# A change to a kernel

A Trainium2 kernel in raw Bass. Each change is traced through the code before it is run; then its result is given, and at the end why.

## The inputs

The reference program's inputs, by name, type and shape:

~~~text
L0_attn_hidden_states: float32 [4, 256, 512]
L0_attn_Wq: float32 [4096, 512]
L0_attn_bq: float32 [4096]
L0_attn_Wk: float32 [1024, 512]
L0_attn_bk: float32 [1024]
L0_attn_Wv: float32 [1024, 512]
L0_attn_bv: float32 [1024]
L0_attn_Wo: float32 [512, 4096]
L0_attn_M: float32 [8, 128, 128]
L0_attn_z: float32 [8, 128]
L0_ffn_W_base: float32 [512, 512]
L0_ffn_b_base: float32 [512]
L0_ffn_W_router: float32 [8, 512]
L0_ffn_A: float32 [8, 16, 512]
L0_ffn_B: float32 [8, 512, 16]
L1_attn_in_proj_w: float32 [18560, 512]
L1_attn_conv_w: float32 [10240, 1, 4]
L1_attn_conv_b: float32 [10240]
L1_attn_dt_bias: float32 [128]
L1_attn_A_log: float32 [128]
L1_attn_D: float32 [128]
L1_attn_norm_w: float32 [8192]
L1_attn_out_proj_w: float32 [512, 8192]
L1_ffn_W_up: float32 [512, 512]
L1_ffn_gate_w: float32 [4, 512]
L1_ffn_expert_bias: float32 [4]
L1_ffn_lora_A: float32 [4, 8, 512]
L1_ffn_lora_B: float32 [4, 512, 8]
~~~

## The kernel

This version passes the check below. Parts that the changes do not touch are left out, as marked.

~~~python
import concourse.bass as bass
import numpy as np
from concourse import mybir
from contextlib import ExitStack
F32 = mybir.dt.float32
F32R = mybir.dt.float32r
ALU = mybir.AluOpType
ACT = mybir.ActivationFunctionType
AX = mybir.AxisListType
P = 128
TOKENS, DIM = 1024, 512
NT = TOKENS // P
# ... lines 13 to 16 left out
AH, AG = 8, 4
DEN_EPS = 1e-6
SH, SP_, SG = 128, 64, 8
GH = SH // SG
UH = GH // 2
CT = UH * SP_ // P
# ... lines 23 to 25 left out
TAPS = 4
# ... lines 27 to 30 left out
STEPS = 2 * NT
ORDER = [14, 10, 11, 15, 12, 13, 16, 17, 6, 0, 1, 7, 2, 3, 4, 5, 8, 9]
LEAD = 8
# ... lines 34 to 36 left out
def taken(nc, sems, name):
    sems.append(nc.alloc_semaphore(name))
    return sems[-1]
def mixer_kernel(nc, x_in, wq, bq, wo, mt, z, ffn0, ffn1, w_in, w_dt, par, dt_bias, a_log, w_out, out):
    sems = []
    with ExitStack() as ctx:
        def sb(name, shape, dt=F32):
            return ctx.enter_context(nc.sbuf_tensor(name, shape, dt))
# ... lines 45 to 48 left out
        bank = ctx.enter_context(nc.psum_tensor("bank", [P, 8, HALF], F32))
        ident = sb("ident", [P, P])
# ... lines 51 to 55 left out
        ssm_norm = Norm(nc, ctx, sems, "pn", x, ident, bank, xn=xdt)
        with ExitStack() as inner:
# ... lines 58 to 62 left out
            front_block(nc, front_sems, x, xh, xl, ident, bank, x_in, wq, bq, wo, mt, z, w, ssm_norm, w_bufs, w_in, w_sems)
        nc.clear_and_free_semaphores(front_sems)
        with ExitStack() as inner:
            ssm_block(nc, inner, sems, cleared, w_sems, ssm_norm, x_saved, ident, bank, x, xh, xl, xdt, w_bufs, w_in, w_dt, par, dt_bias,
                      a_log, w_out, ncs_dram, ecs_dram, units_dram, ffn1, out)
class Norm:
    def __init__(self, nc, ctx, sems, tag, x, ident, bank, xn=None):
        self.x, self.ident, self.bank = x, ident, bank
        def sb(name, shape, dt=F32):
            return ctx.enter_context(nc.sbuf_tensor(f"{tag}_{name}", shape, dt))
        def sem(name):
            return taken(nc, sems, (f"{tag}_{name}"))
        self.xn = sb("xn", [P, 2, DIM]) if xn is None else xn
        self.stats = sb("stats", [P, NT, 6])
        self.mv = sb("mv", [P, NT, 2])
        self.small = sb("small", [P, 6, NT])
        self.var_ready = sem("var_ready")
        self.sd_ready = sem("sd_ready")
        self.xn_ready = sem("xn_ready")
        self.turned = sem("turned")
        self.hi_ready = sem("hi_ready")
        self.lo_ready = sem("lo_ready")
# ... lines 85 to 87 left out
def rsqrt_vector(nc, dve, link, small, sd_ready, waits=1):
    dve.wait_ge(sd_ready, waits)
    link(nc.vector.reciprocal(small[:, 2, :], small[:, 1, :]))
    link(nc.vector.tensor_tensor(small[:, 3, :], small[:, 2, :], small[:, 2, :], ALU.mult))
# ... lines 92 to 97 stand in the diff
def three_pass(nc, out, ah, al, bh, bl, first, last):
    nc.tensor.matmul(out, ah, bh, start=first, stop=False)
    nc.tensor.matmul(out, ah, bl, start=False, stop=False)
    return nc.tensor.matmul(out, al, bh, start=False, stop=last)
def front_block(nc, sems, x, xh, xl, ident, bank, x_in, wq, bq, wo, mt, z, w, next_norm, w_bufs,
                w_in, w_sems):
    with ExitStack() as ctx:
        def sb(name, shape, dt=F32):
            return ctx.enter_context(nc.sbuf_tensor("a_" + name, shape, dt))
        def sem(name):
            return taken(nc, sems, ("a_" + name))
        n = Norm(nc, ctx, sems, "a", x, ident, bank, xn=sb("xn", [P, NT // 2, DIM]))
        en = Norm(nc, ctx, sems, "e0n", x, ident, bank, xn=n.xn)
        HT = NT // 2
# ... lines 112 to 179 left out
        hw_ready = sem("hw_ready")
        hw_turned = sem("hw_turned")
        hwt_hi = sem("hwt_hi")
# ... lines 183 to 188 stand in the diff
        def mo_bank(h):
            return 4 if h == 0 else 3
        def out_bank(h, t):
# ... lines 192 to 202 left out
        with nc.Block() as block:
            @block.sync
            def _(sp):
# ... lines 206 to 221 left out
                sp.sem_inc(in_hi, LEAD)
                sp.sem_inc(in_split, LEAD)
                sp.sem_inc(in_loaded[0], 16)
                sp.sem_inc(in_loaded[1], 16)
# ... lines 226 to 228 left out
            def _(pool):
                nc.gpsimd.memset(ident[:], 1.0).then_inc(zeroed, 1)
# ... lines 231 to 272 left out
                pool.wait_ge(en.xn_ready, HT)
# ... lines 274 to 276 left out
                pool.wait_ge(en.xn_ready, NT)
# ... lines 278 to 285 left out
            def _(act):
# ... lines 287 to 292 left out
                def root(n, hf):
                    tiles = slice(hf * HT, (hf + 1) * HT)
                    act.wait_ge(n.var_ready, hf + 1)
                    nc.scalar.activation(n.small[:, 1, tiles], n.small[:, 0, tiles], ACT.Sqrt).then_inc(n.sd_ready, 1)
                def high(n, t, first):
                    act.wait_ge(n.turned, t + 1)
# ... lines 299 to 309 left out
                def elu_parts(h, hf):
# ... lines 311 to 315 left out
                    nc.scalar.activation(expq[:, cols], q, ACT.Relu, bias=bq_neg[:, h:h + 1],
                                         scale=-1.0).then_inc(act_chain, 1)
                    act.wait_ge(act_chain, n_half)
                    nc.scalar.activation(expq[:, cols], expq[:, cols], ACT.Exp, scale=-1.0)
                    nc.scalar.activation(reluq[:, cols], q, ACT.Relu, bias=bq_sb[:, h:h + 1]).then_inc(q_read, 1)
# ... lines 321 to 352 left out
                def scale_out(t):
# ... lines 354 to 357 left out
                    nc.scalar.activation(scaled_slot(t), bank[:, out_bank(AH - 1, t), :], ACT.Copy,
                                         scale=rden[:, (AH - 1) % 2, t:t + 1]).then_inc(scaled, 1)
# ... lines 360 to 362 left out
                def exponential(hf):
                    tiles = slice(hf * HT, (hf + 1) * HT)
                    act.wait_ge(logits_ready, hf + 1)
                    nc.scalar.activation(sel[:, 0, tiles, :], sel[:, 0, tiles, :], ACT.Exp).then_inc(probs_ready, 1)
# ... lines 367 to 372 stand in the diff
                act.wait_ge(in_hi, LEAD)
                scale_out(4)
                scale_out(5)
                root(en, 0)
                scale_out(6)
                scale_out(7)
                for t in range(HT):
                    high(en, t, turn_bank(t))
# ... lines 381 to 385 left out
                root(en, 1)
                high_of_hw(0)
                high(en, 4, turn_bank(4))
                high(en, 5, turn_bank(5))
                in_high(LEAD, 1)
                in_high(LEAD + 1, 2)
                read_a(4)
                high(en, 6, turn_bank(6))
                read_a(5)
                high(en, 7, turn_bank(7))
# ... lines 396 to 401 stand in the diff
                high(next_norm, 2, next_bank(2))
                high_of_hw(1)
                high(next_norm, 3, next_bank(3))
                nc.scalar.activation(eps[:], ident[:, 0:1], ACT.Sqrt)
            @block.vector
            def _(dve):
                count = [0]
                def link(ins):
                    count[0] += 1
                    ins.then_inc(chain, 1)
                    dve.wait_ge(chain, count[0])
# ... lines 413 to 425 left out
                def scale(n, hf):
                    tiles = slice(hf * HT, (hf + 1) * HT)
                    rsqrt_vector(nc, dve, link, n.small[:, :, tiles], n.sd_ready, hf + 1)
                    link(nc.vector.scalar_tensor_tensor(out=n.small[:, 4, tiles], in0=n.mv[:, tiles, 0], scalar=-1.0,
                                                        in1=n.small[:, 5, tiles], op0=ALU.mult, op1=ALU.mult))
                def normalise(n, t):
                    if t >= HT:
                        dve.wait_ge(n.turned, t - HT + 1)
                    nc.vector.tensor_scalar(n.xn[:, t % HT, :], x[:, t, :], n.small[:, 5, t:t + 1],
                                            n.small[:, 4, t:t + 1], ALU.mult, ALU.add).then_inc(n.xn_ready, 1)
                def low(n, t, first):
                    dve.wait_ge(n.hi_ready, t + 1)
                    cols = slice(t * P, (t + 1) * P)
                    nc.vector.tensor_tensor(xl[:, :, cols], bank[:, first, :].rearrange("p (k c) -> p k c", k=KT),
                                            f(xh[:, :, cols]), ALU.subtract).then_inc(n.lo_ready, 1)
# ... lines 441 to 461 left out
                def add_out(h, t):
                    dve.wait_ge(out_done, h * NT + t + 1)
                    first, den = out_bank(h, t), rden[:, h % 2, t:t + 1]
                    if h >= FUSED:
                        nc.vector.scalar_tensor_tensor(
                            out=x[:, t, :], in0=bank[:, first, :], scalar=den,
                            in1=x[:, t, :], op0=ALU.mult, op1=ALU.add).then_inc(added, 1)
                    else:
                        link(nc.vector.tensor_scalar(den, bank[:, first, ZC + h:ZC + h + 1], DEN_EPS, None, ALU.add))
                        link(nc.vector.reciprocal(den, den))
                        halves = x[:, t, :].rearrange("p (a c) -> p a c", a=2)
                        nc.vector.scalar_tensor_tensor(
                            out=halves, in0=bank[:, first:first + 2, 0:ZC], scalar=den,
                            in1=halves, op0=ALU.mult, op1=ALU.add).then_inc(added, 1)
                for i in range(1, AH + 2):
# ... lines 477 to 491 left out
                    if i <= AH:
                        h = i - 1
                        if h >= FUSED:
# ... lines 495 to 499 left out
                            nc.vector.reciprocal(rden[:, h % 2, :], rden[:, h % 2, :]).then_inc(rden_ready, 1)
# ... lines 501 to 548 left out
                def add_mixed(t):
                    dve.wait_ge(mixed_done, t + 1)
                    dve.wait_ge(biased, t + 1)
# ... lines 552 to 557 stand in the diff
                    nc.vector.tensor_scalar(n.xn[:, t, :], x[:, t, :], next_norm.small[:, 5, t:t + 1],
                                            next_norm.small[:, 4, t:t + 1], ALU.mult, ALU.add).then_inc(next_norm.xn_ready, 1)
                link(last)
                variances(en, 0)
                scale(en, 0)
                for t in range(HT):
                    normalise(en, t)
                for t in range(HT):
                    low(en, t, turn_bank(t))
                for t in range(HT, NT):
                    add_low_part(t - HT)
                    dve.wait_ge(pool_added, t - HT + 1)
                    last = en.statistics(nc, t)
# ... lines 571 to 573 left out
                variances(en, 1)
                scale(en, 1)
                normalise(en, 4)
                normalise(en, 5)
                low_of_hw(0)
                normalise(en, 6)
                normalise(en, 7)
                low(en, 4, turn_bank(4))
                low(en, 5, turn_bank(5))
                add_mixed(0)
                add_mixed(1)
# ... lines 585 to 599 stand in the diff
                low(next_norm, 1, next_bank(1))
                low_of_hw(1)
                low(next_norm, 2, next_bank(2))
                add_mixed(4)
                low(next_norm, 3, next_bank(3))
                for t in range(HT + 1, NT):
                    add_mixed(t)
            @block.tensor
            def _(pe):
                def turn_norm(t):
                    pe.wait_ge(n.xn_ready, t + 1)
                    if t >= HT:
                        pe.wait_ge(n.lo_ready, t - HT + 1)
# ... lines 613 to 615 left out
                    last.then_inc(n.turned, 1)
# ... lines 617 to 652 left out
                for hf in range(2):
                    for t in range(hf * HT, (hf + 1) * HT):
                        turn_norm(t)
                    pe.wait_ge(n.lo_ready, (hf + 1) * HT)
# ... lines 657 to 692 left out
                def turn_again(t):
                    pe.wait_ge(en.xn_ready, t + 1)
                    if t == 0:
                        pe.wait_ge(rden_ready, 2)
# ... lines 697 to 703 stand in the diff
                    last.then_inc(en.turned, 1)
                def products(t):
                    pe.wait_ge(en.lo_ready, t + 1)
# ... lines 707 to 712 left out
                    tok = slice(t * P, (t + 1) * P)
# ... lines 714 to 719 left out
                def base(t):
                    if t == 0:
                        pe.wait_ge(w.w_lo, 3)
                    if t < 2:
                        pe.wait_ge(en.lo_ready, t + 3)
# ... lines 725 to 728 left out
                    tok = slice(t * P, (t + 1) * P)
# ... lines 730 to 732 left out
                def turn_hw(hf):
                    pe.wait_ge(hw_ready, (hf + 1) * HT)
                    pe.wait_ge(a_read, 4 if hf == 0 else 8)
                    for q in range(HT):
                        last = nc.tensor.transpose(bank[0:ER, 3, q * P:(q + 1) * P], hw[:, hf * HT + q, :], ident[:])
                    last.then_inc(hw_turned, 1)
                def low_rank(t):
                    hf, cols = t // HT, slice(t % HT * P, (t % HT + 1) * P)
                    pe.wait_ge(hwt_ready, hf + 1)
# ... lines 742 to 748 stand in the diff
                        pe.wait_ge(a_read, NT - 1)
                    if t == 3:
                        pe.wait_ge(next_norm.lo_ready, 1)
                    for k in range(KT):
# ... lines 753 to 759 stand in the diff
                    products(t)
                base(0)
                base(1)
# ... lines 763 to 786 left out
                pe.wait_ge(next_norm.lo_ready, HT)
                pe.wait_ge(in_split, LEAD + 1)
                project_half(nc, bank, in_h, in_l, xh, xl, LEAD, 0)
class ExpertWeights:
    def __init__(self, nc, ctx, sems, tag, w_base, w_a, w_router, w_b, bias, experts, rank):
        self.nc, self.sources = nc, (w_base, w_a, w_router, w_b, bias)
        self.experts, self.ER = experts, experts * rank
        def sb(name, shape, dt=F32):
            return ctx.enter_context(nc.sbuf_tensor(f"{tag}_{name}", shape, dt))
# ... lines 796 to 799 left out
        self.bias = sb("bias", [P, bias.shape[-1]])
# ... lines 801 to 803 left out
    def load(self, sp):
        w_base, w_a, w_router, w_b, bias = self.sources
# ... lines 806 to 809 left out
        sp.dma_start(self.bias[:], bias.to_broadcast([P, bias.shape[-1]])).then_inc(self.loaded, 16)
# ... lines 811 to 829 left out
        last = three_pass(nc, bank[:, 2 * (j % 2) + hf, :], w_h[:, j % 2, k, :], w_l[:, j % 2, k, :],
                          xh[:, k, cols], xl[:, k, cols], k == 0, k == KT - 1)
    return last
def ssm_block(nc, ctx, sems, cleared, w_sems, n, x_saved, ident, bank, acc, xh, xl, xdt, w_bufs, w_in, w_dt, par, dt_bias, a_log, w_out,
              ncs_dram, ecs_dram, units_dram, ffn, out):
    def sb(name, shape, dt=F32):
        return ctx.enter_context(nc.sbuf_tensor("m_" + name, shape, dt))
    def sem(name):
        return taken(nc, sems, ("m_" + name))
# ... lines 839 to 850 left out
    z_h = sb("z_h", [P, 2, CT, P], F32R)
# ... lines 852 to 858 left out
    z_l = sb("z_l", [P, 2, CT, P], F32R)
    wo_raw = sb("wo_raw", [P, WO_BUFS, DIM])
    wo_h = sb("wo_h", [P, CT, DIM], F32R)
    wo_l = sb("wo_l", [P, CT, DIM], F32R)
# ... lines 863 to 869 left out
    bias = sb("bias", [P, 1])
# ... lines 871 to 899 left out
    xn = wo_raw
    spare = w_raw[:].rearrange("p a k c -> p (a k c)")
# ... lines 902 to 910 left out
    csmall = small_part(6 * NT).rearrange("p (i t) -> p i t", i=6)
# ... lines 912 to 955 left out
    gate_done = sem("gate_done")
# ... lines 957 to 980 left out
    acc_added = sem("acc_added")
# ... lines 982 to 990 left out
    csd_ready = sem("csd_ready")
# ... lines 992 to 997 left out
    xn_ready = sem("xn_ready")
# ... lines 999 to 1027 left out
    def at(g, s):
        return g * STEPS + (s + 1 + STEPS)
# ... lines 1030 to 1035 left out
    def gate_at(g, m):
        return g * GATES + ((m // TILES) * GATES + gate_index[m % TILES] + 1 + GATES)
# ... lines 1038 to 1043 left out
    def behind(kind, s):
        return kind != "lead" and (s >= 0 or kind != "first")
# ... lines 1046 to 1053 left out
    def made_in(kind, s):
        if not own(kind):
            return []
        if not paired(kind, s):
            return [s]
# ... lines 1059 to 1064 stand in the diff
        return g + s // STEPS, s % STEPS
    def has_tile(kind, m):
        return kind != "last" if m >= LEAD else kind != "lead"
# ... lines 1068 to 1080 left out
    LAST = SG - 1
    HT = NT // 2
# ... lines 1083 to 1098 left out
    with nc.Block() as block:
        @block.sync
        def _(sp):
            sp.wait_ge(cleared, 1)
            sp.dma_start(dt_raw, w_dt.rearrange("p k h -> p (k h)")).then_inc(dt_loaded, 16)
            for counted in (clamped, decay_ready, mt_ready, x_turned, xdt_ready, diag_done, y_ready, sq_ready,
                            sq_summed, z_ready, zh_ready, zl_ready, out_done, acc_added):
                sp.sem_inc(counted, STEPS)
            for counted in (xdd_ready, off_done, off_ready):
                sp.sem_inc(counted, STEPS // 2)
            for counted in (first_tap, conv_done, silu_done):
                sp.sem_inc(counted, LEAD_CONVS)
            sp.sem_inc(gate_done, LEAD_GATES)
            sp.sem_inc(proj_done, LEAD)
# ... lines 1113 to 1132 left out
            def load_experts():
                sp.wait_ge(z_ready, at(LAST, NT - 1))
                sp.wait_ge(w_split, tile_at(LAST, LEAD - 1))
# ... lines 1136 to 1138 left out
                for part in range(3):
                    sp.dma_start(b_raw[part * ER:(part + 1) * ER, :], w_b).then_inc(ew_loaded, 16)
                sp.dma_start(bias_sb, e_bias.to_broadcast([P, E_N])).then_inc(ew_loaded, 16)
            def load_residual():
                sp.wait_ge(x_stored, 16)
                sp.wait_ge(z_ready, at(LAST, NT - 1))
# ... lines 1145 to 1147 left out
            sp.dma_start(bias[:], dt_bias).then_inc(bias_loaded, 16)
            sp.dma_start(alog[:], a_log).then_inc(bias_loaded, 16)
            sp.dma_start(par_all[:], par).then_inc(par_loaded, 16)
            sp.dma_start(x_saved, acc[:]).then_inc(x_stored, 16)
# ... lines 1152 to 1174 left out
            def step(g, s, kind):
# ... lines 1176 to 1188 left out
                for m in EARLY[s] + LATE[s]:
                    if has_tile(kind, m) and has_tile(kind, m + 5):
                        sp.wait_ge(w_split, tile_at(g, m + 2))
                        sp.sem_inc(load_begun, 1)
# ... lines 1193 to 1201 left out
            for t in range(NT):
                sp.wait_ge(added, t + 1)
                sp.dma_start(out[t], acc[:, t, :]).then_inc(stored, 16)
            sp.wait_ge(stored, 16 * NT)
        @block.gpsimd
        def _(pool):
# ... lines 1208 to 1214 left out
            def prepare(s):
                if s == STEPS - 1:
                    pool.wait_ge(units_stored, 16)
                    pool.wait_ge(unit_loaded[0], 16)
                    nc.gpsimd.memset(acc[:], 0.0).then_inc(acc_zeroed, 1)
# ... lines 1220 to 1245 left out
            def step(g, s, kind):
# ... lines 1247 to 1258 left out
                if kind == "last" and s == NT:
                    pool.wait_ge(z_ready, at(LAST, NT - 1))
                    pool.wait_ge(w_split, tile_at(LAST, LEAD - 1))
# ... lines 1262 to 1277 left out
            def add_residual(t):
                pool.wait_ge(xs_loaded[0], 16)
                pool.wait_ge(scaled, t - 1)
                nc.gpsimd.tensor_tensor(acc[:, t, :], acc[:, t, :], xs[:, t, :], ALU.add).then_inc(residual_added, 1)
            run(step, prepare)
            pool.wait_ge(xn_ready, HT)
            pool.wait_ge(ew_hi, 4)
            pool.wait_ge(sq_summed, at(LAST, STEPS - 1))
# ... lines 1286 to 1289 left out
        def _(act):
# ... lines 1291 to 1293 left out
            def evict(g, m):
                act.wait_ge(proj_done, tile_at(g, m))
                n = m % TILES
                src, dst = both(m).rearrange("p a c -> p (a c)"), place(m)
                free = NT - 1 if n >= LEAD else -1
                if is_conv[n]:
                    act.wait_ge(conv_par_ready, g + (2 if n >= LEAD else 1))
                    act.wait_ge(z_ready if ORDER[n] < 2 else y_ready, at(g, free))
                    w = conv_par(m)
                    nc.scalar.activation(dst, src, ACT.Identity, bias=par_conv[:, w + TAPS:w + TAPS + 1],
                                         scale=par_conv[:, w + TAPS - 1:w + TAPS]).then_inc(first_tap, 1)
                else:
                    if ORDER[n] in (8, 9):
                        act.wait_ge(cb_last_done, g + m // TILES + 2)
                        act.wait_ge(cb_across_done, g + m // TILES + 2)
                    else:
                        act.wait_ge(z_ready, at(g, free))
                    nc.scalar.activation(dst, src, ACT.Silu).then_inc(gate_done, 1)
# ... lines 1312 to 1314 left out
            def decay(g, s):
# ... lines 1316 to 1319 left out
                for h in range(UH):
                    own_row = unit[:, half, NT * UH + t * UH + h:NT * UH + t * UH + h + 1]
                    last = nc.scalar.activation(mt[:, s % ROW_BUFS, h, :], mt[:, s % ROW_BUFS, h, :], ACT.Relu,
                                                bias=own_row)
# ... lines 1324 to 1326 left out
                nc.scalar.activation(slot, slot, ACT.Exp, scale=-1.0).then_inc(decay_ready, 1)
            def wo_high(g, half, k):
# ... lines 1329 to 1332 left out
                nc.scalar.activation(wo_h[:, k, :], wo_raw[:, k % WO_BUFS, :], ACT.Identity,
                                     scale=par_dn[:, nw:nw + 1]).then_inc(wo_hi, 1)
# ... lines 1335 to 1337 left out
            nc.scalar.activation(n.small[:, 1, tiles], n.small[:, 0, tiles], ACT.Sqrt).then_inc(n.sd_ready, 1)
            act.wait_ge(dt_loaded, 16)
            nc.scalar.activation(dt_h, dt_raw.rearrange("p (k h) -> p k h", k=KT), ACT.Copy).then_inc(dt_hi, 1)
            for t in range(HT, NT):
                act.wait_ge(n.turned, t + 1)
# ... lines 1343 to 1345 left out
            def prepare(s):
                if s == NT:
                    act.wait_ge(bias_loaded, 32)
                    nc.scalar.activation(a_pos[:], alog[:], ACT.Exp).then_inc(a_ready, 1)
                    for hf in range(2):
                        cols = slice(hf * HALF, (hf + 1) * HALF)
                        act.wait_ge(dt_mm, hf + 1)
                        nc.scalar.activation(abs_exp[:, cols], bank[:, 4 + hf, :], ACT.Abs,
                                             bias=bias[:, 0:1]).then_inc(abs_ready, 1)
                        act.wait_ge(abs_ready, hf + 1)
                        nc.scalar.activation(abs_exp[:, cols], abs_exp[:, cols], ACT.Exp, scale=-1.0).then_inc(e_ready, 1)
                        nc.scalar.activation(positive[:, cols], bank[:, 4 + hf, :], ACT.Relu,
                                             bias=bias[:, 0:1]).then_inc(positive_ready, 1)
                if s == 13:
                    act.wait_ge(ncs_ready, 1)
                    v = ncs.rearrange("p (b c s) -> p b c s", b=SEQS, c=CHUNKS)
                    nc.scalar.activation(ecs[:], v[:, :, 1, :], ACT.Exp, scale=-1.0)
                    for b in range(SEQS):
                        last = nc.scalar.activation(end[:, b, :], v[:, b, 0, :], ACT.Exp, bias=neg_last[:, b:b + 1])
                    last.then_inc(exps_ready, 1)
            def square_and_high(g, s):
# ... lines 1367 to 1369 left out
                act.wait_ge(z_ready, at(g, s))
                act.wait_ge(out_done, at(g, s - 2))
                nc.scalar.activation(z_h[:, s % 2, :, :], zg[:], ACT.Copy).then_inc(zh_ready, 1)
# ... lines 1373 to 1379 stand in the diff
                if kind == "lead" and s == NT + 2:
                    act.wait_ge(ratio_ready, 1)
                    nc.scalar.activation(square, abs_exp, ACT.Square).then_inc(square_ready, 1)
                    act.wait_ge(square_ready, 1)
                    nc.scalar.activation(series, square, ACT.Copy, scale=1.0 / 13.0).then_inc(square_ready, 1)
# ... lines 1385 to 1389 left out
                if ahead(kind, s + 2) and not (kind == "lead" and s == STEPS - 1):
# ... lines 1391 to 1398 left out
                if kind == "lead" and s == STEPS - 1:
# ... lines 1400 to 1402 left out
                        square_and_high(g, made)
                for m in EARLY[s]:
# ... lines 1405 to 1410 stand in the diff
                        evict(g, m)
                        w_high(g, m + 2)
# ... lines 1413 to 1415 left out
                for m in LATE[s]:
                    if has_tile(kind, m):
                        silu(g, m)
                if kind == "last" and s == NT + 1:
                    act.wait_ge(ew_loaded, 112)
                    act.wait_ge(proj_done, tile_at(LAST, LEAD - 1))
# ... lines 1422 to 1427 left out
                if kind == "last" and s == STEPS - 2:
                    act.wait_ge(crs_ready, 1)
                    for t in (2, 3):
                        nc.scalar.activation(acc[:, t, :], acc[:, t, :], ACT.Identity,
                                             scale=csmall[:, 5, t:t + 1]).then_inc(scaled, 1)
            def root_of_sums(hf):
                act.wait_ge(cvar_ready, hf + 1)
                tiles = slice(hf * HT, (hf + 1) * HT)
                nc.scalar.activation(csmall[:, 1, tiles], csmall[:, 0, tiles], ACT.Sqrt).then_inc(csd_ready, 1)
            def root_of_variance(hf):
                act.wait_ge(nvar_ready, hf + 1)
                tiles = slice(hf * HT, (hf + 1) * HT)
                nc.scalar.activation(n.small[:, 1, tiles], n.small[:, 0, tiles], ACT.Sqrt).then_inc(nsd_ready, 1)
            def high(t):
                act.wait_ge(y_ready, at(LAST, STEPS - 1))
# ... lines 1443 to 1445 left out
            def normalise_by_act(t):
                act.wait_ge(scale_ready, 1)
                act.wait_ge(xn_turned, t - HT + 1)
                nc.scalar.activation(xn[:, t % HT, :], acc[:, t, :], ACT.Identity, bias=n.small[:, 4, t:t + 1],
                                     scale=n.small[:, 5, t:t + 1]).then_inc(xn_by_act, 1)
# ... lines 1451 to 1458 left out
            def lora_high(hf):
                act.wait_ge(hw_turned, hf + 1)
                act.wait_ge(out_done, at(LAST, STEPS - 1))
# ... lines 1462 to 1483 left out
        def _(dve):
            count = [0]
            def link(ins):
                count[0] += 1
                ins.then_inc(chain, 1)
                dve.wait_ge(chain, count[0])
# ... lines 1490 to 1501 left out
            nc.vector.tensor_scalar(n.small[:, 0, tiles], n.mv[:, tiles, 1], LN_EPS, None, ALU.add).then_inc(n.var_ready, 1)
# ... lines 1503 to 1505 left out
            for t in range(HT, NT):
                nc.vector.tensor_scalar(norm_x(t), acc[:, t, :], n.small[:, 5, t:t + 1], n.small[:, 4, t:t + 1],
                                        ALU.mult, ALU.add).then_inc(n.xn_ready, 1)
            dve.wait_ge(cleared, 1)
            for t in range(HT, NT):
# ... lines 1511 to 1516 left out
                nc.vector.tensor_tensor(xl[:, :, cols], bank[:, norm_bank(t), :].rearrange("p (k c) -> p k c", k=KT),
                                        f(xh[:, :, cols]), ALU.subtract).then_inc(n.lo_ready, 1)
# ... lines 1519 to 1593 left out
                        ins.then_inc(tap_chain, 1)
                        dve.wait_ge(tap_chain, (conv_at(g, m) - LEAD_CONVS - 1) * (TAPS - 2) + back)
                ins.then_inc(conv_done, 1)
# ... lines 1597 to 1603 stand in the diff
                half, t = divmod(s, NT)
                dve.wait_ge(unit_loaded[half], (g + 1) * 16)
                dve.wait_ge(x_turned, at(g, s))
# ... lines 1607 to 1612 left out
            def wo_low(g, half, k):
                dve.wait_ge(wo_hi, wo_at(g, half, k))
                nw = 2 * CT + half * CT + k
                nc.vector.scalar_tensor_tensor(out=wo_l[:, k, :], in0=wo_raw[:, k % WO_BUFS, :],
                                               scalar=par_dn[:, nw:nw + 1], in1=f(wo_h[:, k, :]),
# ... lines 1618 to 1663 left out
            def make_z(g, s):
# ... lines 1665 to 1668 left out
                if t == 0:
                    dve.wait_ge(gate_done, gate_at(g, half * LEAD - 1))
                nc.vector.tensor_tensor(zg[:], y[:], gate[:, half, :, t * P:(t + 1) * P],
                                        ALU.mult).then_inc(z_ready, 1)
            def step(g, s, kind):
                half, t = divmod(s, NT)
                if behind(kind, s - 2):
# ... lines 1676 to 1681 stand in the diff
                    dve.wait_ge(w_split, tile_at(LAST, LEAD - 1))
                    for ct in range(CT):
                        nc.vector.tensor_scalar(d_mat[:, ct, :], ident[:], par_dn[:, CT + ct:CT + ct + 1], None,
                                                ALU.mult).then_inc(d_ready, 1)
                    nc.vector.tensor_tensor(stacked, ident[0:2 * AE, 0:AE], ident[0:2 * AE, AE:2 * AE],
# ... lines 1687 to 1723 left out
                if kind == "lead" and s == STEPS - 1:
                    times_dt(g, s + 1)
                if ahead(kind, s + 2):
                    mask(g, s + 2)
                if made_last(kind, s):
                    make_y(g, s)
# ... lines 1730 to 1736 stand in the diff
                    prepare_late(s)
                for m in LATE[s]:
                    if has_tile(kind, m):
                        taps(g, m)
            def variance_of_sums(hf):
                tiles = slice(hf * HT, (hf + 1) * HT)
                dve.wait_ge(ssum_done, hf + 1)
                dve.wait_ge(w_split, tile_at(LAST, LEAD - 1))
                nc.vector.tensor_scalar(csmall[:, 0, tiles], bank[:, 3, tiles], 1.0 / INTER, SSM_EPS,
# ... lines 1746 to 1752 stand in the diff
                    dve.wait_ge(residual_added, t - 1)
                else:
                    dve.wait_ge(combined, t + 1 if t < 2 else t - 1)
                return n.statistics(nc, t)
            def variance(hf, last):
                link(last)
                for t in range(hf * HT, (hf + 1) * HT):
                    last = nc.vector.bn_aggr(n.mv[:, t, :], n.stats[:, t, :])
                link(last)
                tiles = slice(hf * HT, (hf + 1) * HT)
                nc.vector.tensor_scalar(n.small[:, 0, tiles], n.mv[:, tiles, 1], LN_EPS, None,
                                        ALU.add).then_inc(nvar_ready, 1)
            def variance_to_scale(hf):
                tiles = slice(hf * HT, (hf + 1) * HT)
# ... lines 1767 to 1769 left out
            def normalise(t):
                if t >= HT:
                    dve.wait_ge(xn_turned, t - HT + 1)
                nc.vector.tensor_scalar(xn[:, t % HT, :], acc[:, t, :], n.small[:, 5, t:t + 1], n.small[:, 4, t:t + 1],
                                        ALU.mult, ALU.add).then_inc(xn_ready, 1)
# ... lines 1775 to 1778 left out
            def combine(t):
                dve.wait_ge(xs_loaded[t // HT], 16)
                dve.wait_ge(acc_added, at(LAST, NT + t))
                nc.vector.scalar_tensor_tensor(out=acc[:, t, :], in0=acc[:, t, :], scalar=csmall[:, 5, t:t + 1],
                                               in1=xs[:, t, :], op0=ALU.mult, op1=ALU.add).then_inc(combined, 1)
# ... lines 1784 to 1807 left out
            def lora_low(hf):
                dve.wait_ge(hwt_hi, hf + 1)
                middle = slice(ER, 2 * ER)
                nc.vector.tensor_tensor(hwt[middle, hf, :], bank[middle, hf, :], f(hwt[middle, hf, :]),
                                        ALU.subtract).then_inc(hwt_ready, 1)
            def add_experts(t):
# ... lines 1814 to 1823 stand in the diff
            for t in range(HT):
                normalise(t)
            add_out(LAST, STEPS - 1)
# ... lines 1827 to 1832 left out
            combine(4)
            combine(5)
            combine(6)
            combine(7)
# ... lines 1837 to 1841 left out
            dve.sem_inc(scale_ready, 1)
# ... lines 1843 to 1858 left out
        def _(pe):
            def project(g, m, hf):
                if hf == 0:
# ... lines 1862 to 1865 left out
                    else:
                        pe.wait_ge(gate_done, gate_at(g, before))
# ... lines 1868 to 1900 left out
            def across(g, s, kind):
# ... lines 1902 to 1904 left out
                if paired(kind, s):
                    pe.wait_ge(acc_added, at(g, s - 2))
                else:
                    pe.wait_ge(y_ready, at(g, NT - 1))
                for ct in range(CT):
                    last = nc.tensor.matmul(bank[:, across_bank(kind, s), ct * P:(ct + 1) * P], xdd[:, ct * P:(ct + 1) * P],
                                            cb_across[:, s % NT // CHUNKS, :], start=True, stop=True)
                last.then_inc(off_done, 1)
            def add_up(g, s):
# ... lines 1914 to 1930 stand in the diff
                cols = slice(hf * HALF, (hf + 1) * HALF)
                for k in range(KT):
# ... lines 1933 to 1935 left out
            pe.wait_ge(n.lo_ready, HT)
            pe.wait_ge(w_split, tile_at(-1, LEAD + 1))
            project_half(nc, bank, w_h, w_l, xh, xl, LEAD + 1, 0)
            pe.wait_ge(cleared, 1)
            for t in range(HT, NT):
                pe.wait_ge(n.xn_ready, t + 1)
                for k in range(KT):
                    last = nc.tensor.transpose(bank[:, norm_bank(t), k * P:(k + 1) * P],
                                               norm_x(t)[:, k * P:(k + 1) * P], ident[:])
                last.then_inc(n.turned, 1)
            pe.wait_ge(dt_split, 1)
            dt_half(0).then_inc(dt_mm, 1)
            def prepare(s):
                if s == NT:
                    pe.wait_ge(n.lo_ready, NT)
# ... lines 1951 to 1975 left out
            def step(g, s, kind):
# ... lines 1977 to 2005 left out
                    add_up(g, s - 1)
                if kind == "last" and s == STEPS - 4:
# ... lines 2008 to 2013 stand in the diff
                pe.wait_ge(sq_summed, at(LAST, NT + (hf + 1) * HT - 1))
                pe.wait_ge(gate_done, gate_at(LAST, LEAD - 1))
# ... lines 2016 to 2019 left out
            def turn_norm(t):
                if t < HT + 2:
                    pe.wait_ge(xn_ready, t + 1)
                else:
                    pe.wait_ge(xn_by_act, t - HT - 1)
                if t == 2:
                    pe.wait_ge(y_ready, at(LAST, STEPS - 1))
                if t == 3:
                    pe.wait_ge(off_ready, pair(LAST, STEPS - 1))
# ... lines 2029 to 2058 left out
            def base(t, ks=range(KT)):
# ... lines 2060 to 2063 left out
                if t == 1:
                    pe.wait_ge(acc_added, at(LAST, STEPS - 1))
# ... lines 2066 to 2120 left out
    tiles = w[:INTER * 2 + 2 * SG * P].reshape(-1, P, KT, P).transpose(0, 3, 2, 1)
# ... lines 2122 to 2158 left out
~~~

## The check

Each version is built for the chip and then run in the instruction-level simulator with its race detector on. The run must end, and the outputs must be finite and agree with the reference within bounds. A version can fail by a data race, a semaphore race, a deadlock, NaN or inf, wrong values, a read of memory that it has not written, or a refusal by the build. The simulator fills memory that was never written with NaN and refuses most reads of bytes that still belong to an earlier tile.

## Change 1, to the kernel above

~~~diff
--- before.py
+++ after.py
@@ -92,6 +92,14 @@
     link(nc.vector.tensor_tensor(small[:, 4, :], small[:, 3, :], small[:, 0, :], ALU.mult))
     link(nc.vector.tensor_scalar(small[:, 3, :], small[:, 4, :], -0.5, 1.5, ALU.mult, ALU.add))
     link(nc.vector.tensor_tensor(small[:, 5, :], small[:, 2, :], small[:, 3, :], ALU.mult))
+def rsqrt_through_bank(nc, dve, link, small, part, sd_ready, waits):
+    dve.wait_ge(sd_ready, waits)
+    nc.vector.reciprocal(small[:, 2, :], small[:, 1, :])
+    link(nc.vector.reciprocal(part[:, 0, :], small[:, 1, :]))
+    link(nc.vector.tensor_tensor(part[:, 1, :], part[:, 0, :], small[:, 2, :], ALU.mult))
+    link(nc.vector.tensor_tensor(part[:, 2, :], part[:, 1, :], small[:, 0, :], ALU.mult))
+    link(nc.vector.tensor_scalar(part[:, 1, :], part[:, 2, :], -0.5, 1.5, ALU.mult, ALU.add))
+    link(nc.vector.tensor_tensor(small[:, 5, :], part[:, 1, :], small[:, 2, :], ALU.mult))
 def turn_idle(nc, bank, ident, count, spare=7):
     for _ in range(count):
         nc.tensor.transpose(bank[:, spare, 0:P], ident[:], ident[:])
@@ -183,6 +191,8 @@
         hwt_ready = sem("hwt_ready")
         mixed_done = sem("mixed_done")
         mixed = sem("mixed")
+        next_scale = sem("next_scale")
+        next_by_act = sem("next_by_act")
         FUSED = AH - 2
         def q_bank(i, hf):
             return 2 * i + hf if i < 2 else (2 * (i - 2) + hf) % 3
@@ -367,6 +377,11 @@
                 def high_of_hw(hf):
                     act.wait_ge(hw_turned, hf + 1)
                     nc.scalar.activation(hwt_h[:, hf, :], bank[0:ER, 3, :], ACT.Copy).then_inc(hwt_hi, 1)
+                def normalise_by_act(t):
+                    act.wait_ge(next_scale, 1)
+                    act.wait_ge(en.turned, NT)
+                    nc.scalar.activation(n.xn[:, t, :], x[:, t, :], ACT.Identity, bias=next_norm.small[:, 4, t:t + 1],
+                                         scale=next_norm.small[:, 5, t:t + 1]).then_inc(next_by_act, 1)
                 def in_high(m, loads):
                     act.wait_ge(in_loaded[m % W_BUFS], 16 * loads)
                     nc.scalar.activation(in_h[:, m % 2, :, :], in_raw[:, m % W_BUFS, :, :], ACT.Copy).then_inc(in_hi, 1)
@@ -396,6 +411,8 @@
                 read_a(6)
                 root(next_norm, 0)
                 read_a(7)
+                normalise_by_act(2)
+                normalise_by_act(3)
                 exponential(1)
                 high(next_norm, 0, next_bank(0))
                 high(next_norm, 1, next_bank(1))
@@ -552,6 +569,14 @@
                     nc.vector.tensor_tensor(x[:, t, :], x[:, t, :], bank[:, 4 + t % 4, :], ALU.add).then_inc(mixed, 1)
                     dve.wait_ge(mixed, t + 1)
                     return next_norm.statistics(nc, t)
+                def scale_next():
+                    tiles = slice(0, HT)
+                    part = bank[:, 0, 0:3 * HT].rearrange("p (i t) -> p i t", i=3)
+                    rsqrt_through_bank(nc, dve, link, next_norm.small[:, :, tiles], part, next_norm.sd_ready, 1)
+                    link(nc.vector.scalar_tensor_tensor(
+                        out=next_norm.small[:, 4, tiles], in0=next_norm.mv[:, tiles, 0], scalar=-1.0,
+                        in1=next_norm.small[:, 5, tiles], op0=ALU.mult, op1=ALU.mult))
+                    dve.sem_inc(next_scale, 1)
                 def normalise_next(t):
                     if t == 0:
                         dve.wait_ge(en.turned, NT)
@@ -585,15 +610,14 @@
                 add_mixed(2)
                 add_low_part(4)
                 low(en, 6, turn_bank(6))
-                last = add_mixed(3)
                 add_low_part(5)
                 low(en, 7, turn_bank(7))
-                link(last)
+                link(add_mixed(3))
                 add_low_part(6)
                 variances(next_norm, 0)
-                scale(next_norm, 0)
-                for t in range(HT):
-                    normalise_next(t)
+                scale_next()
+                normalise_next(0)
+                normalise_next(1)
                 add_low_part(7)
                 choose(1)
                 low(next_norm, 0, next_bank(0))
@@ -697,7 +721,7 @@
                     if t in (2, 3):
                         pe.wait_ge(scaled, t - 1)
                     if t >= HT:
-                        pe.wait_ge(en.lo_ready, 2 if t == 4 else t if t >= 6 else 1)
+                        pe.wait_ge(en.lo_ready, 2 if t == 4 else t - 1 if t >= 6 else 1)
                     for k in range(KT):
                         last = nc.tensor.transpose(bank[:, turn_bank(t), k * P:(k + 1) * P],
                                                    en.xn[:, t % HT, k * P:(k + 1) * P], ident[:])
@@ -742,7 +766,10 @@
                     three_pass(nc, bank[:, 4 + t % 4, :], hwt_h[:, hf, cols], hwt_l[:, hf, cols],
                                b_h[:], b_l[:], False, True).then_inc(mixed_done, 1)
                 def turn_next(t):
-                    pe.wait_ge(next_norm.xn_ready, t + 1)
+                    if t < 2:
+                        pe.wait_ge(next_norm.xn_ready, t + 1)
+                    else:
+                        pe.wait_ge(next_by_act, t - 1)
                     if t < 2:
                         pe.wait_ge(en.lo_ready, NT - t)
                     if t == 2:
@@ -753,7 +780,7 @@
                         last = nc.tensor.transpose(bank[:, next_bank(t), k * P:(k + 1) * P],
                                                    n.xn[:, t, k * P:(k + 1) * P], ident[:])
                     last.then_inc(next_norm.turned, 1)
-                turn_idle(nc, bank, ident, 12, spare=3)
+                turn_idle(nc, bank, ident, 26, spare=3)
                 for t in range(HT):
                     turn_again(t)
                 for t in range(HT):
@@ -1059,6 +1086,8 @@
         return [s - 1] if behind(kind, s - 1) else []
     def made_last(kind, s):
         return kind == "last" and s == NT - 1
+    def sum_bank(g, s):
+        return 2 if g == LAST and s == STEPS - 1 else 7
     def across_bank(kind, s):
         return 7 if paired(kind, s) else 5
     def normal(g, s):
@@ -1373,7 +1402,7 @@
             def step(g, s, kind):
                 half, t = divmod(s, NT)
                 for m in EARLY[s]:
-                    if has_tile(kind, m):
+                    if has_tile(kind, m) and not (kind == "last" and s == NT):
                         evict(g, m)
                         if has_tile(kind, m + 2):
                             w_high(g, m + 2)
@@ -1405,6 +1434,7 @@
                     if has_tile(kind, m) and is_conv[m % TILES]:
                         silu(g, m)
                 if made_last(kind, s):
+                    evict(g, LEAD - 1)
                     square_and_high(g, s)
                 for m in LATE[s]:
                     if has_tile(kind, m):
@@ -1597,7 +1627,7 @@
             def add_out(g, s):
                 dve.wait_ge(out_done, at(g, s))
                 dve.wait_ge(acc_zeroed, 1)
-                nc.vector.tensor_tensor(acc[:, s % NT, :], acc[:, s % NT, :], bank[:, 7, :],
+                nc.vector.tensor_tensor(acc[:, s % NT, :], acc[:, s % NT, :], bank[:, sum_bank(g, s), :],
                                         ALU.add).then_inc(acc_added, 1)
             def times_dt(g, s):
                 g, s = g + s // STEPS, s % STEPS
@@ -1676,6 +1706,9 @@
                     add_out(g, s - 2)
                 if kind == "last" and s == STEPS - 3:
                     variance_of_sums(0)
+                if kind == "last" and s == STEPS - 1:
+                    combine(0)
+                    combine(1)
                 if s == NT and kind in ("first", "middle"):
                     copy_conv_par(g + 1)
                 if s == NT - 1 and kind == "last":
@@ -1730,7 +1763,6 @@
                     make_z(g, s)
                 if kind == "last" and s == STEPS - 2:
                     sums_to_scale(0)
-                    combine(0)
                 if s == STEPS - 1 and kind in ("first", "middle"):
                     times_dt(g, s + 1)
                 if kind == "lead":
@@ -1746,7 +1778,12 @@
                                         ALU.mult, ALU.add).then_inc(cvar_ready, 1)
             def sums_to_scale(hf):
                 tiles = slice(hf * HT, (hf + 1) * HT)
-                rsqrt_vector(nc, dve, link, csmall[:, :, tiles], csd_ready, hf + 1)
+                if hf == 0:
+                    part = bank[:, 0, 0:3 * HT].rearrange("p (i t) -> p i t", i=3)
+                    dve.wait_ge(gate_done, gate_at(LAST, LEAD - 1))
+                    rsqrt_through_bank(nc, dve, link, csmall[:, :, tiles], part, csd_ready, 1)
+                else:
+                    rsqrt_vector(nc, dve, link, csmall[:, :, tiles], csd_ready, 2)
                 dve.sem_inc(crs_ready, 1)
             def statistics(t):
                 if t in (2, 3):
@@ -1814,10 +1851,9 @@
                 dve.wait_ge(lora_done, t + 1)
                 nc.vector.tensor_tensor(acc[:, t, :], acc[:, t, :], bank[:, base_bank(t), :], ALU.add).then_inc(added, 1)
             run(step, prepare)
-            add_out(LAST, STEPS - 2)
-            combine(1)
             statistics(0)
             statistics(1)
+            add_out(LAST, STEPS - 2)
             statistics(2)
             variance(0, statistics(3))
             variance_to_scale(0)
@@ -1914,17 +1950,17 @@
                 g, s = g + s // STEPS, s % STEPS
                 half, t = divmod(s, NT)
                 pe.wait_ge(zh_ready, at(g, s))
-                pe.wait_ge(acc_added, at(g, s - 1))
+                pe.wait_ge(acc_added, at(g, s - (2 if g == LAST and s == STEPS - 1 else 1)))
                 if s % 2 == 0 and not (g == LAST and s >= NT):
                     pe.wait_ge(off_ready, pair(g, s + 1))
                 for ct in range(CT):
                     if t == 0:
                         pe.wait_ge(wo_split, wo_at(g, half, ct))
-                    nc.tensor.matmul(bank[:, 7, :], z_h[:, s % 2, ct, :], wo_h[:, ct, :], start=ct == 0, stop=False)
-                    nc.tensor.matmul(bank[:, 7, :], z_h[:, s % 2, ct, :], wo_l[:, ct, :], start=False, stop=False)
+                    nc.tensor.matmul(bank[:, sum_bank(g, s), :], z_h[:, s % 2, ct, :], wo_h[:, ct, :], start=ct == 0, stop=False)
+                    nc.tensor.matmul(bank[:, sum_bank(g, s), :], z_h[:, s % 2, ct, :], wo_l[:, ct, :], start=False, stop=False)
                 pe.wait_ge(zl_ready, at(g, s))
                 for ct in range(CT):
-                    last = nc.tensor.matmul(bank[:, 7, :], z_l[:, s % 2, ct, :], wo_h[:, ct, :], start=False,
+                    last = nc.tensor.matmul(bank[:, sum_bank(g, s), :], z_l[:, s % 2, ct, :], wo_h[:, ct, :], start=False,
                                             stop=ct == CT - 1)
                 last.then_inc(out_done, 1)
             def dt_half(hf):
@@ -2008,6 +2044,8 @@
                     sums(0)
                 if s != STEPS - 1:
                     for m in todo[1:]:
+                        if kind == "lead" and m == LEAD + 6:
+                            turn_idle(nc, bank, ident, 20)
                         project(g, m, 0)
                         project(g, m, 1)
             def sums(hf):
~~~

### Trace

1. Hunks in order.
 - `rsqrt_through_bank`: new helper; scratch rows in PSUM, root in `small[:, 5, :]`.
 - Front: semaphores `next_scale`, `next_by_act`.
 - Front ACT: `normalise_by_act(t)`, called for tiles 2 and 3 after `read_a(7)`.
 - Front DVE: `scale_next()` uses bank 0, columns 0 to 11; `link(add_mixed(3))` moves behind `low(en, 7, ...)`; `normalise_next` runs for tiles 0 and 1 only.
 - Front PE: `en.lo_ready` wait for t = 6, 7 falls from 6, 7 to 5, 6; `turn_next` waits on `next_by_act` for t of 2 and 3; idle turns 12 to 26 in bank 3.
 - ssm: `sum_bank` puts the last sum in bank 2; `add_up` and `add_out` use it; the `acc_added` wait becomes s - 2 for that step.
 - ssm ACT: the eviction of tile 7 moves from step 8 to step 7 in "last".
 - ssm DVE: `combine(0)`, `combine(1)` at step 15; `sums_to_scale(0)` through bank 0; `add_out(LAST, 14)` after two statistics.
 - ssm PE: 20 idle turns in bank 7 before lead tile 14.

2. `rsqrt_through_bank`. Does the unlinked `nc.vector.reciprocal(small[:, 2, :], ...)` reach its reader? The next reciprocal is linked. The Trainium skill's PSUM page states that the VectorE queue is strict FIFO, and the printed `variance` uses the same form: a loop of `bn_aggr` with only `link(last)` before all of `mv` is read. The data reads r, r², r²·var, 1.5 - 0.5·r²·var, then the product with r. Each `tensor_tensor` has one PSUM input and one SBUF input, and every write is fp32. That is legal by the same page, which limits a VectorE instruction to one tensor input from PSUM.

3. `scale_next` in bank 0. DVE has already run `low(en, 7, ...)`, which waits for `hi_ready` 8, so all `en` turns and ACT reads of them are over. The next turn, `turn_next(0)`, waits for `next_norm.xn_ready` 1, which `normalise_next(0)` gives after `scale_next`. `turn_bank` and the product banks are left out; the printed waits show no other user of bank 0 in that window.

4. `turn_again` waits. t = 4 waits 2, t = 5 waits 1, t = 6 waits 5 (low of tile 4), t = 7 waits 6 (low of tile 5). This suits two alternating banks. The body of `turn_bank` is not printed, so it stays open.

5. `normalise_by_act`. Are its operands ready? `dve.sem_inc(next_scale, 1)` follows a link, and `add_mixed(2)`, `add_mixed(3)` waited on `mixed` before that. Slots 2 and 3 of `n.xn` were last read by turns of `en` tiles 6 and 7, closed by `act.wait_ge(en.turned, NT)`. `turn_next(2)` waits for `next_by_act` 1 and `turn_next(3)` for 2. Inside the front block the handover closes.

6. The two tiles that left DVE took their increments with them. `normalise_next` ends in `.then_inc(next_norm.xn_ready, 1)`. Calls before: t = 0, 1, 2, 3, so 4. Calls now: t = 0, 1, so 2. ACT increments `next_by_act` instead. Does anyone count `next_norm.xn_ready` later?

7. `front_block(..., ssm_norm, ...)` receives it as `next_norm`, and `ssm_block(nc, inner, sems, cleared, w_sems, ssm_norm, ...)` as `n`. It is one object. Is its semaphore reset between the blocks? `ssm_norm = Norm(nc, ctx, sems, ...)` takes it from `sems`, while the clear is `nc.clear_and_free_semaphores(front_sems)`. The value 2 carries over.

8. In ssm, DVE runs `for t in range(HT, NT)` with `.then_inc(n.xn_ready, 1)`: four increments, 2 to 6. PE runs
 `for t in range(HT, NT): pe.wait_ge(n.xn_ready, t + 1)`.
 By hand: t = 4 waits for 5, met after tile 6; t = 5 waits for 6, met after tile 7; t = 6 waits for 7; t = 7 waits for 8. The total was 4 + 4 = 8, equal to the last wait. It is now 2 + 4 = 6.

9. Could something else supply the two? The printed SP `sem_inc` list names `clamped`, `xdd_ready`, `gate_done` and others, not `n.xn_ready`. The local `xn_ready = sem("xn_ready")` of `ssm_block` is a separate semaphore ("m_xn_ready"), incremented by `normalise`. The diff adds no increment of `n.xn_ready`. Unchanged left-out lines would need to hold two surplus increments for the wait to pass; the old count of exactly 8 leaves no sign of any.

10. Consequence: PE stops at t = 6 with `n.turned` at 6. ACT's `act.wait_ge(n.turned, t + 1)` for t = 6 asks for 7 and stops, and DVE's lows for tiles 6 and 7 never come. PE's later `pe.wait_ge(n.lo_ready, NT)` is never reached. Nothing on any queue can raise the count.

11. Remaining ssm places. `add_up(LAST, 15)` into bank 2: tile 7's projection uses banks 2 and 3, and `sums` on PE waits for `gate_done` of that tile. In the tail, `xn_ready` 1 comes before `add_out(LAST, 15)`, so a turn in bank 2 would collide; the turn banks are left out. `combine(0)` at step 15 waits for `acc_added` at step 8, long met. The eviction of tile 7 at step 7 waits for `proj_done` of tile 7; the lines placing that projection are left out. The 20 idle turns rest on bank 7's unprinted use in the lead.

12. Weighing. The open bank questions are possible faults on unseen lines. The shortfall in `n.xn_ready` is certain on every schedule and is met at the start of the ssm block, before any of the changed ssm steps run. The forecast is a hang: PE waiting for 7 on a semaphore that ends at 6.

Verdict before the run: it deadlocks (chance of passing: 4 in 100).

### Result

The version deadlocked.

~~~text
DeadlockException: Deadlock detected!
simulate(): machine quiescent with 61 timeline(s) still parked — deadlock:
  core 0 I-12813: parked on SemWait { wait: SyncWait { sync_type: semaphore, id: 102, ant_name: Some("pn_xn_ready"), wait_mode: sem_ge_imm, wait_value: Some(7), wait_reg: None }, receive_overhead_ns: 29 }
  core 0 I-12
~~~

## Trying a fix

Steps 6 to 8 found it: `pn_xn_ready`, semaphore 102, parked at 7 is the ssm PE wait for t = 6. The message is cut there. The repair rebases that wait to the two carried increments: t - 1 asks 3 to 6, exactly the DVE normalisations.

~~~diff
--- before.py
+++ after.py
@@ -1975,5 +1975,5 @@
             pe.wait_ge(cleared, 1)
             for t in range(HT, NT):
-                pe.wait_ge(n.xn_ready, t + 1)
+                pe.wait_ge(n.xn_ready, t - 1)
                 for k in range(KT):
                     last = nc.tensor.transpose(bank[:, norm_bank(t), k * P:(k + 1) * P],
~~~

Two increments remain from the front block, so t = 4 to 7 now wait for 3, 4, 5 and 6, each given by the DVE write of that same tile; no wait is met early. What remains is what the hang hid: the last sum in bank 2, scratch in bank 0, and tile 7's earlier eviction, whose partners are on left-out lines. The printed waits show no certain fault there, so a pass is likely. Chance of passing: 82 in 100.

The patched version passed the check.

The run confirms that the rebased wait ends the hang and that the doubts about banks hid no second fault the check could find; the patched version was not run on a chip. The patch cures the fault, adds no order and gives up no part of the change. It ties the ssm wait to the front block's split of tiles; two increments raised behind a wait for `next_norm.xn_ready` to reach 2 would be another place to mend. Without that wait they could meet the waits of `turn_next(0)` and `turn_next(1)` before the tiles are written.

## Why change 1 failed

A cumulative wait needs every increment it counts, including those carried in from an earlier block. The rule comes from the code: the count is taken from `sems`, so the clear of `front_sems` leaves it standing. What protected the PE loop before was the balance of the sums, 4 + 4 against a last wait of 8.

A chip would be harmed too (not run): the wait is unsatisfiable, which the Trainium skill's page on debugging hangs lists as a usual cause.

The trace in hindsight. Steps 6 to 8 decided it, and they hold. Step 9 rested on left-out lines holding no surplus increment, and the message settles that. Step 4's "two alternating banks", step 3's bank 0 users and step 11's bank 2 and bank 7 doubts rested on lines not printed. The patched version keeps the change's lines there, so the check found no fault in them; that says nothing about the chip. Step 2 leaned on FIFO order, which alone does not make a same-engine read safe; here it stands together with the wait in `link` on the second reciprocal's increment, which in FIFO order covers the first reciprocal too.

To carry over. When part of a loop moves to another engine and signals a new semaphore, recount every later wait on the old semaphore, including those in a following block that receives the same object without a clear.
